# A change to a kernel

A Trainium2 kernel in raw Bass. Each change is traced through the code before it is run; then its result is given, and at the end why.

## The inputs

From the reference program:

~~~python
kernel_name = 'mk_conv_seq_d1_conv_nhwc96_fe286c'
_drawn_inputs = setup_inputs
def setup_inputs(seed: int = 0):
    np.random.seed(seed)
    _w = jnp.asarray
    def _rec_inputs():
        import jax
        import jax.numpy as jnp
        _gk = jax.random.key(seed)
        x = -9.26e-05 + 0.9999 * jax.random.normal(jax.random.fold_in(_gk, 1), (8, 512, 96, 96), jnp.float32)
        return x
    x = _rec_inputs()
    def _L0_conv_setup():
        import jax, jax.numpy as jnp
        import numpy as np
        B, C, H, W = (8, 512, 96, 96)
        CQ = C // 8
        NEG = jnp.float32(1e+30)
        ks = jax.random.split(jax.random.key(seed), 8)
        s = 0.05
        return {'x': jax.random.normal(ks[0], (B, C, H, W), jnp.float32), 'Wq': jax.random.normal(ks[1], (CQ, C), jnp.float32) * s, 'bq': jnp.zeros((CQ,), jnp.float32), 'Wk': jax.random.normal(ks[2], (CQ, C), jnp.float32) * s, 'bk': jnp.zeros((CQ,), jnp.float32), 'Wv': jax.random.normal(ks[3], (C, C), jnp.float32) * s, 'bv': jnp.zeros((C,), jnp.float32), 'gamma': jnp.full((1,), 0.1, jnp.float32)}
    _L0_conv_all = _L0_conv_setup()
    _L0_conv_in = {k: v for k, v in _L0_conv_all.items() if k in ('Wq', 'bq', 'Wk', 'bk', 'Wv', 'bv', 'gamma', )}
    del _L0_conv_all
    return {
        "x": x,
        "L0_conv_Wq": _L0_conv_in["Wq"],
        "L0_conv_bq": _L0_conv_in["bq"],
        "L0_conv_Wk": _L0_conv_in["Wk"],
        "L0_conv_bk": _L0_conv_in["bk"],
        "L0_conv_Wv": _L0_conv_in["Wv"],
        "L0_conv_bv": _L0_conv_in["bv"],
        "L0_conv_gamma": _L0_conv_in["gamma"],
    }
def setup_inputs(seed=0):
    import zlib
    import numpy as np
    out = dict(_drawn_inputs(seed))
    spreads = {'L0_conv_bq': (0.0, 0.321), 'L0_conv_bk': (0.0, 0.8), 'L0_conv_bv': (0.0, 0.8)}
    factors = {}
    for name, (base, spread) in spreads.items():
        noise = np.random.default_rng([zlib.crc32(name.encode()), seed]).standard_normal(out[name].shape)
        drawn = base * np.exp(spread * noise) if base else spread * noise
        out[name] = jnp.asarray(drawn.astype(out[name].dtype))
    for name, factor in factors.items():
        out[name] = (out[name] * factor).astype(out[name].dtype)
    return out
~~~

## The kernel

This version passes the check below. Parts that the changes do not touch are left out, as marked.

~~~python
from contextlib import ExitStack
import concourse.bass as bass
from concourse import mybir
ALU = mybir.AluOpType
ACT = mybir.ActivationFunctionType
AX_X = mybir.AxisListType.X
F32 = mybir.dt.float32
F32R = mybir.dt.float32r
P = 128
N = 96
POS = N * N
ROWS = 4
CP = ROWS * N
CHUNKS = N // ROWS
PAIRS = CHUNKS // 2
TILES = CP // P
SUB = 2
SP_ = SUB * N
SUBS = N // SUB
ERING = 4
GROUP = 4
GROUPS = N // GROUP
RING = 3
TRIPLES = CHUNKS // RING
WIDE = 128
def criss_cross_attention(nc, x, wqk_t, wv_t, bqk, bv, gamma, out):
    B, C = x.shape[0], x.shape[1]
    CT = C // P
    CQ = wqk_t.shape[1] // 2
    assert x.shape[2] == N and x.shape[3] == N and C % P == 0 and 2 * CQ == P and CP % P == 0
    v_dram = nc.dram_tensor("v_scratch", (B, POS, C), F32, kind="Internal").ap()
    kq_dram = nc.dram_tensor("kq_scratch", (B, 2, CQ, POS), F32, kind="Internal").ap()
    e_dram = nc.dram_tensor("e_scratch", (2, B, N, N, N), F32, kind="Internal").ap()
# ... lines 34 to 38 left out
    with ctx:
        def sb(name, shape, dt=F32, at=None):
            return (at or ctx).enter_context(nc.sbuf_tensor(name, shape, dt))
        def sem(name):
            return ctx.enter_context(nc.semaphore(name))
        X = sb("X", [P, CT, POS])
        Wv_hi = sb("Wv_hi", [P, CT, C], F32R)
        Wv_lo = sb("Wv_lo", [P, CT, C], F32R)
        Wqk_hi = sb("Wqk_hi", [P, CT, P], F32R)
        Wqk_lo = sb("Wqk_lo", [P, CT, P], F32R)
        bqk_sb = sb("bqk_sb", [P, 1])
        gamma_sb = sb("gamma_sb", [P, 1])
        kq = sb("kq", [P, 2, SP_])
        E = sb("E", [N, RING * GROUP, N])
        E_rows = E[:, 0:ERING * SUB, :].rearrange("p (e r) n -> p e r n", r=SUB)
        E_cols = E[:, :, :].rearrange("p (e r) n -> p e r n", r=GROUP)
        mx = sb("mx", [N, 2, N])
        zs = sb("zs", [N, 2, N])
        with ExitStack() as s1:
            x_split = sb("x_split", [P, 2, 2, CT, CP], F32R, s1)
            gap = sb("gap", [P, POS - 4 * CT * CP - (TILES + 1) * C], F32, s1)
            v_out = sb("v_out", [P, TILES, C], F32, s1)
            bv_row = sb("bv_row", [P, C], F32, s1)
        with ExitStack() as s2:
            KQ = sb("KQ", [P, POS], F32, s2)
        with ExitStack() as s3:
            V = sb("V", [P, RING, ROWS, C], F32, s3)
            Pe = sb("Pe", [N, RING, ROWS, N], F32, s3)
            Pt = sb("Pt", [P, RING, CP + WIDE - N], F32, s3)
            st = sb("st", [N, 4, N], F32, s3)
            ident = sb("ident", [N, N], F32, s3)
        slot_rows = 2 * CT * CP // N
        gap_rows = (gap.shape[1]) // N
        bank = [ctx.enter_context(nc.psum_tensor(f"bank{i}", [P, 512], F32)) for i in range(8)]
        v_ps, kq_ps, e_ps = bank[0:2], bank[2:4], bank[4:6]
        ce_ps = bank[5:8]
        t_ps, o_ps = bank[2:5], bank[6:8] + bank[0:2]
        consts_in = sem("consts_in")
        kq_padded = sem("kq_padded")
        w_hi_made = sem("w_hi_made")
        w_lo_made = sem("w_lo_made")
# ... lines 80 to 83 left out
        v_summed = sem("v_summed")
# ... lines 85 to 89 left out
        sync_stages = sem("sync_stages")
        kq_in = sem("kq_in")
# ... lines 92 to 97 left out
        c_summed = sem("c_summed")
        c_maxed = sem("c_maxed")
        c_shifted = sem("c_shifted")
        c_exped = sem("c_exped")
        c_masking = sem("c_masking")
        c_masked = sem("c_masked")
        c_stored = [sem(f"c_stored{j}") for j in range(RING)]
        z_summed = sem("z_summed")
        ident_made = sem("ident_made")
        st_turned = sem("st_turned")
        st_step = sem("st_step")
        st_exped = sem("st_exped")
        f_turned = sem("f_turned")
        f_made = sem("f_made")
        v_in = [sem(f"v_in{j}") for j in range(RING)]
        p_in = [sem(f"p_in{j}") for j in range(RING)]
        pads_made = sem("pads_made")
        p_scaled = sem("p_scaled")
        p_turned = sem("p_turned")
        pt_made = sem("pt_made")
        o_summed = sem("o_summed")
        o_added = sem("o_added")
        out_stored = [sem(f"out_stored{j}") for j in range(2)]
        def g_no(b, along, p, c):
            return b * (2 * CHUNKS) + CHUNKS * along + p * RING + c
        START = {x_in[0]: 16, x_in[1]: 16, kq_stored: 16, **{s: 16 for s in v_stored + e_stored + c_stored},
                 out_stored[0]: 16 * PAIRS, out_stored[1]: 16 * PAIRS,
                 kq_evicted: 3, v_evicted: 2, v_summed: TILES + 1, e_shifted: 2, c_shifted: 3, e_summed: 1,
                 c_summed: 2, pt_made: 3, p_turned: 3, o_summed: 2 * ROWS + 1, o_added: 4}
        def past(s, n):
            return n + START[s]
        block = ctx.enter_context(nc.Block())
        @block.sync
        def _(sp):
            for s in (*x_in, *v_stored, kq_stored, *e_stored, *c_stored, *out_stored):
                sp.sem_inc(s, START[s])
            sp.dma_start(X[:, 0, 0:CT * C].rearrange("p (t n) -> p t n", t=CT),
                         wv_t.rearrange("(t p) n -> p t n", p=P)).then_inc(consts_in, 16)
            sp.dma_start(X[:, 1, 0:CT * P].rearrange("p (t n) -> p t n", t=CT),
                         wqk_t.rearrange("(t p) n -> p t n", p=P)).then_inc(consts_in, 16)
            sp.dma_start(bqk_sb[:, :], bqk).then_inc(consts_in, 16)
            sp.dma_start(gamma_sb[:, :], gamma.to_broadcast((P, 1))).then_inc(consts_in, 16)
            sp.wait_ge(w_hi_made, 2)
            sp.wait_ge(w_lo_made, 2)
            def load_x(b, p, c):
                j, n = c % 2, p + c // 2
                sp.wait_ge(x_in[j], past(x_in[j], 16 * (b * PAIRS + n)))
                sp.wait_ge(out_stored[j], past(out_stored[j], 16 * ((b - 1) * PAIRS + n + 1)))
                at = bass.ds((p * 2 + c) * CP, CP)
                sp.dma_start(X[:, :, at], x_v[b, :, :, at]).then_inc(x_in[j], 16)
            def store_v(b, p, c, s):
                sp.wait_ge(v_evicted, past(v_evicted, b * (TILES * CHUNKS) + p * (2 * TILES) + TILES * c + s + 1))
                sp.dma_start(v_dram[b, bass.ds(p * (2 * CP) + (TILES * c + s) * P, P), :], v_out[:, s, :])\
                    .then_inc(v_stored[s], 16)
            def store_kq(b, p, c, v):
                u = 2 * c + v
                sp.wait_ge(kq_evicted, past(kq_evicted, b * SUBS + p * 4 + u + 1))
                sp.dma_start(kq_dram[b, :, :, bass.ds((p * 4 + u) * SP_, SP_)].rearrange("t c n -> c t n"),
                             kq[0:CQ, :, :]).then_inc(kq_stored, 16)
            def store_e(b, p, c, v):
                u = 2 * c + v
                sp.wait_ge(e_exped, b * SUBS + p * 4 + u + 1)
                sp.dma_start(e_dram[1, b, :, bass.ds((p * 4 + u) * SUB, SUB), :], E_rows[:, u % ERING, :, :])\
                    .then_inc(e_stored[u % ERING], 16)
            def load_kq(b, first_row, rows):
                at = slice(first_row * N, (first_row + rows) * N)
                sp.dma_start(KQ[:, at], kq_dram[b, :, :, at].rearrange("t c n -> (t c) n")).then_inc(kq_in, 16)
            def store_c(b, p, c):
                sp.wait_ge(c_masked, b * GROUPS + p * RING + c + 1)
                sp.dma_start(e_dram[0, b, :, bass.ds((p * RING + c) * GROUP, GROUP), :], E_cols[:, c, :, :])\
                    .then_inc(c_stored[c], 16)
            def load_attention(b, along, p, c):
                g = g_no(b, along, p, c)
                at = bass.ds((p * RING + c) * ROWS, ROWS)
                sp.wait_ge(p_turned, past(p_turned, g - 2))
                sp.dma_start(Pe[:, c, :, :], e_dram[along, b, :, at, :]).then_inc(p_in[c], 16)
                sp.wait_ge(o_summed, past(o_summed, (g - 2) * ROWS))
                sp.dma_start(V[0:N, c, :, :], (v_by_row if along else v_by_column)[b, :, at, :])\
                    .then_inc(v_in[c], 16)
            def store_out(b, p, c):
                sp.wait_ge(o_added, past(o_added, (b * (2 * CHUNKS) + CHUNKS + p * 2 + c + 1) * ROWS))
                at = bass.ds((p * 2 + c) * CP, CP)
                sp.dma_start(out_v[b, :, :, at], X[:, :, at]).then_inc(out_stored[c % 2], 16)
            def next_x(b, p, c, drains):
                load_x(b, p, c)
                if drains:
                    store_out(b - 1, p, c + 2)
            def first_stage(b, drains):
                next_x(b, 0, 2, drains)
                sp.wait_ge(o_summed, past(o_summed, b * (2 * CHUNKS * ROWS)))
                sp.dma_start(bv_row[:, :], bv.to_broadcast((P, C))).then_inc(bv_in, 16)
                def stores(p, c, part_of_kq=False):
                    store_kq(b, p, c, 0)
                    store_v(b, p, c, 0)
                    if part_of_kq:
                        load_kq(b, 2 * slot_rows, gap_rows)
                    store_v(b, p, c, 1)
                    store_kq(b, p, c, 1)
                    store_e(b, p, c, 0)
                    store_v(b, p, c, 2)
                    store_e(b, p, c, 1)
# ... lines 199 to 202 left out
                for c in range(5):
                    if c < 3:
                        next_x(b, PAIRS - 3, c + 3, drains and c == 0)
                    stores(PAIRS - 3, c)
                sp.wait_ge(v_summed, past(v_summed, (b + 1) * (TILES * CHUNKS) - TILES))
                sp.sem_inc(sync_stages, 1)
                load_kq(b, 0, slot_rows)
                stores(PAIRS - 1, 1, part_of_kq=True)
            def other_stages(b, last):
                sp.wait_ge(v_summed, past(v_summed, (b + 1) * (TILES * CHUNKS)))
                load_kq(b, slot_rows, slot_rows)
                for s in range(TILES):
                    sp.wait_ge(v_stored[s], past(v_stored[s], (b + 1) * (16 * CHUNKS)))
                sp.sem_inc(sync_stages, 1)
                sp.wait_ge(kq_stored, past(kq_stored, (b + 1) * (16 * SUBS)))
                load_kq(b, 2 * slot_rows + gap_rows, N - 2 * slot_rows - gap_rows)
                with sp.Fori(0, TRIPLES) as p:
                    for c in range(RING):
                        store_c(b, p, c)
                for j in range(ERING):
                    sp.wait_ge(e_stored[j], past(e_stored[j], (b + 1) * (16 * SUBS // ERING)))
                sp.sem_inc(sync_stages, 1)
                for j in range(RING):
                    sp.wait_ge(c_stored[j], past(c_stored[j], (b + 1) * (16 * TRIPLES)))
                sp.sem_inc(sync_stages, 1)
                for c in range(RING):
                    load_attention(b, 0, 0, c)
                with sp.Fori(1, TRIPLES) as p:
                    for c in range(RING):
                        load_attention(b, 0, p, c)
                if last:
                    for c in range(RING):
                        load_attention(b, 1, 0, c)
                    with sp.Fori(0, CHUNKS // (2 * RING) - 1) as p:
                        for c in range(2 * RING):
                            load_attention(b, 1, p * 2 + 1 + c // RING, c % RING)
                            store_out(b, p * RING, c)
                    for c in range(RING):
                        load_attention(b, 1, TRIPLES - 1, c)
                        store_out(b, PAIRS - RING, c)
                    for c in range(RING):
                        store_out(b, PAIRS - RING, RING + c)
                else:
                    with sp.Fori(0, TRIPLES - 1) as p:
                        for c in range(RING):
                            load_attention(b, 1, p, c)
                    for c in range(RING):
                        load_attention(b, 1, TRIPLES - 1, c)
                        if c:
                            store_out(b, 0, c - 1)
                    for c in range(2):
                        next_x(b + 1, 0, c, True)
            for c in range(2):
                load_x(0, 0, c)
            first_stage(0, False)
            with sp.Fori(0, B - 1) as b:
                other_stages(b, False)
                first_stage(b + 1, True)
            other_stages(B - 1, True)
            for j in range(2):
                sp.wait_ge(out_stored[j], past(out_stored[j], 16 * PAIRS * B))
        @block.gpsimd
        def _(pool):
            def split_x(b, p, c):
                pool.wait_ge(x_hi_made, b * CHUNKS + p * 2 + c + 1)
                nc.gpsimd.tensor_tensor(x_split[:, c % 2, 1, :, :], X[:, :, bass.ds((p * 2 + c) * CP, CP)],
                                        x_split[:, c % 2, 0, :, :].bitcast(F32), ALU.subtract)\
                    .then_inc(x_lo_made, 1)
            def mask(b, p, c):
                pool.wait_ge(c_exped, b * GROUPS + p * RING + c + 1)
                pool.sem_inc(c_masking, 1)
                nc.gpsimd.affine_select(out=E_cols[:, c, :, :], in_=E_cols[:, c, :, :], compare_op=ALU.not_equal,
                                        fill=0.0, base=0, pattern=[[0, GROUP], [-1, N]], channel_multiplier=1)\
                    .then_inc(c_masked, 1)
            def scale(b, along, p, c):
                pool.wait_ge(p_in[c], 16 * (b * (2 * TRIPLES) + along * TRIPLES + p + 1))
                f = mx[:, along, bass.ds((p * RING + c) * ROWS, ROWS)].unsqueeze(2).to_broadcast((N, ROWS, N))
                nc.gpsimd.tensor_tensor(Pe[:, c, :, :], Pe[:, c, :, :], f, ALU.mult)\
                    .then_inc(p_scaled, 1)
            with pool.Fori(0, B) as b:
                with pool.Fori(0, PAIRS) as p:
                    for c in range(2):
                        split_x(b, p, c)
                with pool.Fori(0, TRIPLES) as p:
                    for c in range(RING):
                        mask(b, p, c)
                pool.wait_ge(c_summed, past(c_summed, (b + 1) * (2 * GROUPS)))
                pool.sem_inc(c_masking, 1)
                nc.gpsimd.memset(ident[:, :], 0.0).then_inc(ident_made, 1)
                pool.wait_ge(ident_made, b * 2 + 1)
                pool.sem_inc(c_masking, 1)
                nc.gpsimd.affine_select(out=ident[:, :], in_=ident[:, :], compare_op=ALU.not_equal, fill=1.0,
                                        base=0, pattern=[[-1, N]], channel_multiplier=1).then_inc(ident_made, 1)
                nc.gpsimd.memset(V[N:P, 0, :, :], 0.0).then_inc(pads_made, 1)
                pool.wait_ge(f_made, (b + 1) * 2)
                scale(b, 0, 0, 0)
                nc.gpsimd.memset(V[N:P, 1, :, :], 0.0).then_inc(pads_made, 1)
                scale(b, 0, 0, 1)
                nc.gpsimd.memset(V[N:P, 2, :, :], 0.0).then_inc(pads_made, 1)
                scale(b, 0, 0, 2)
                for along in range(2):
                    with pool.Fori(1 - along, TRIPLES) as p:
                        for c in range(RING):
                            scale(b, along, p, c)
        @block.scalar
        def _(act):
            act.sem_inc(kq_evicted, START[kq_evicted])
            act.sem_inc(pt_made, START[pt_made])
            act.wait_ge(consts_in, 64)
            nc.scalar.activation(Wv_hi[:, :, :], X[:, 0, 0:CT * C].rearrange("p (t n) -> p t n", t=CT),
                                 ACT.Copy).then_inc(w_hi_made, 1)
            nc.scalar.activation(Wqk_hi[:, :, :], X[:, 1, 0:CT * P].rearrange("p (t n) -> p t n", t=CT),
                                 ACT.Copy).then_inc(w_hi_made, 1)
            def round_x(b, p, c):
                j, n = c % 2, p + c // 2
                act.wait_ge(x_in[j], past(x_in[j], 16 * (b * PAIRS + n + 1)))
                act.wait_ge(v_summed, past(v_summed, (b * CHUNKS + p * 2 + c - 1) * TILES))
                nc.scalar.activation(x_split[:, j, 0, :, :], X[:, :, bass.ds((p * 2 + c) * CP, CP)], ACT.Copy)\
                    .then_inc(x_hi_made, 1)
            def evict_kq(b, p, c, v):
                u = 2 * c + v
                act.wait_ge(kq_summed, b * CHUNKS + p * 2 + c + 1)
                act.wait_ge(e_summed, past(e_summed, b * SUBS + p * 4 + u))
                act.wait_ge(kq_stored, past(kq_stored, 16 * (b * SUBS + p * 4 + u)))
                for i in range(2):
                    rows = slice(i * CQ, (i + 1) * CQ)
# ... lines 329 to 335 left out
            def gather_q(b, p, c, v):
                u = (p * RING + c) * 2 + v
                act.wait_ge(c_summed, past(c_summed, b * (2 * GROUPS) + u - 1))
                src = KQ[CQ:2 * CQ, :].rearrange("p (h w) -> p w h", w=N)[:, bass.ds(u * 2, 2), :]
                nc.scalar.activation(kq[0:CQ, v, :].rearrange("p (w h) -> p w h", w=2), src, ACT.Copy)\
                    .then_inc(q_gathered, 1)
            def exponentials_c(b, p, c):
                act.wait_ge(c_shifted, past(c_shifted, b * GROUPS + p * RING + c + 1))
                nc.scalar.activation(E_cols[:, c % RING, :, :], E_cols[:, c % RING, :, :], ACT.Exp)\
                    .then_inc(c_exped, 1)
            def copy_turned(b, along, p, c):
                g = g_no(b, along, p, c)
                act.wait_ge(p_turned, past(p_turned, g + 1))
                act.wait_ge(o_summed, past(o_summed, (g - 2) * ROWS))
                nc.scalar.activation(Pt[0:N, c, 0:CP], t_ps[c][0:N, 0:CP], ACT.Copy)\
                    .then_inc(pt_made, 1)
            with act.Fori(0, B) as b:
                act.wait_ge(o_summed, past(o_summed, b * (2 * CHUNKS * ROWS)))
                round_x(b, 0, 0)
                def step(p, c, more):
                    evict_kq(b, p, c, 0)
                    if more:
                        round_x(b, p, c + 1)
                    evict_kq(b, p, c, 1)
                    exponentials(b, p, 2 * c)
                    exponentials(b, p, 2 * c + 1)
                with act.Fori(0, PAIRS - 1) as p:
                    for c in range(2):
                        step(p, c, True)
                for c in range(2):
                    step(PAIRS - 1, c, c == 0)
                act.wait_ge(kq_in, 64 * (b + 1))
                for c in range(RING):
                    for v in range(2):
                        gather_q(b, 0, c, v)
                    if c == RING - 1:
                        exponentials_c(b, 0, 0)
                with act.Fori(0, TRIPLES - 1) as p:
                    for c in range(RING, 2 * RING):
                        for v in range(2):
                            gather_q(b, p, c, v)
                        exponentials_c(b, p, c - 2)
                exponentials_c(b, TRIPLES - 1, 1)
                exponentials_c(b, TRIPLES - 1, 2)
                act.wait_ge(st_step, b * 6 + 3)
                nc.scalar.activation(st[:, 1:3, :], st[:, 1:3, :], ACT.Exp).then_inc(st_exped, 1)
                for along in range(2):
                    with act.Fori(0, TRIPLES) as p:
                        for c in range(RING):
                            copy_turned(b, along, p, c)
        @block.vector
        def _(dve):
            dve.sem_inc(v_evicted, START[v_evicted])
            dve.sem_inc(e_shifted, START[e_shifted])
            dve.sem_inc(c_shifted, START[c_shifted])
            dve.sem_inc(o_added, START[o_added])
            nc.vector.memset(kq[CQ:P, :, :], 0.0).then_inc(kq_padded, 1)
            for hi, lo, slot, n in ((Wv_hi, Wv_lo, 0, CT * C), (Wqk_hi, Wqk_lo, 1, CT * P)):
                dve.wait_ge(w_hi_made, slot + 1)
                nc.vector.tensor_tensor(lo[:, :, :], X[:, slot, 0:n].rearrange("p (t n) -> p t n", t=CT),
                                        hi[:, :, :].bitcast(F32), ALU.subtract).then_inc(w_lo_made, 1)
            def evict_v(b, p, c, s):
                t = TILES * c + s
                dve.wait_ge(v_summed, past(v_summed, b * (TILES * CHUNKS) + p * (2 * TILES) + t + 1))
                dve.wait_ge(v_stored[s], past(v_stored[s], 16 * (b * CHUNKS + p * 2 + c)))
                nc.vector.tensor_tensor(v_out[:, s, :], v_ps[t % 2][:, :], bv_row[:, :], ALU.add)\
                    .then_inc(v_evicted, 1)
# ... lines 403 to 423 left out
            def shift_c(b, p, c):
                ps, m = group_of(p, c)
                dve.wait_ge(c_stored[c % RING], past(c_stored[c % RING], 16 * (b * TRIPLES + p + c // RING)))
                dve.wait_ge(c_maxed, b * GROUPS + p * RING + c + 1)
                nc.vector.tensor_tensor(E_cols[:, c % RING, :, :], ps, m.unsqueeze(2).to_broadcast((N, GROUP, N)),
                                        ALU.subtract).then_inc(c_shifted, 1)
            def sum_c(b, p, c):
                dve.wait_ge(c_masked, b * GROUPS + p * RING + c + 1)
                nc.vector.tensor_reduce(zs[:, 0, bass.ds((p * RING + c) * GROUP, GROUP)], E_cols[:, c % RING, :, :],
                                        AX_X, ALU.add).then_inc(z_summed, 1)
# ... lines 434 to 444 left out
            with dve.Fori(0, B) as b:
                dve.wait_ge(bv_in, 16 * (b + 1))
                def step(p, c):
                    evict_v(b, p, c, 0)
                    evict_v(b, p, c, 1)
                    shift(b, p, 2 * c)
                    evict_v(b, p, c, 2)
                    sum_z(b, p, 2 * c)
                    shift(b, p, 2 * c + 1)
                    sum_z(b, p, 2 * c + 1)
# ... lines 455 to 475 left out
                    shift_c(b, TRIPLES - 2, c - 1)
                sum_c(b, TRIPLES - 1, 0)
                shift_c(b, TRIPLES - 1, 2)
                sum_c(b, TRIPLES - 1, 1)
                sum_c(b, TRIPLES - 1, 2)
                turned = t_ps[0][0:N, 0:2 * N].rearrange("p (k n) -> p k n", k=2)
                steps = b * 6
                dve.wait_ge(st_turned, b + 1)
                dve.wait_ge(z_summed, (b + 1) * (SUBS + GROUPS))
                nc.vector.tensor_tensor(st[:, 0, :], turned[:, 0, :], mx[:, 0, :], ALU.max).then_inc(st_step, 1)
                dve.wait_ge(st_step, steps + 1)
                nc.vector.tensor_tensor(st[:, 1, :], mx[:, 0, :], st[:, 0, :], ALU.subtract).then_inc(st_step, 1)
                nc.vector.tensor_tensor(st[:, 2, :], turned[:, 0, :], st[:, 0, :], ALU.subtract).then_inc(st_step, 1)
                dve.wait_ge(st_exped, b + 1)
                nc.vector.tensor_tensor(st[:, 0, :], st[:, 1, :], zs[:, 0, :], ALU.mult).then_inc(st_step, 1)
                nc.vector.tensor_tensor(st[:, 3, :], turned[:, 1, :], st[:, 2, :], ALU.mult).then_inc(st_step, 1)
                dve.wait_ge(st_step, steps + 5)
                nc.vector.tensor_tensor(st[:, 0, :], st[:, 0, :], st[:, 3, :], ALU.add).then_inc(st_step, 1)
                dve.wait_ge(st_step, steps + 6)
                nc.vector.reciprocal(st[:, 3, :], st[:, 0, :]).then_inc(f_turned, 1)
                dve.wait_ge(f_turned, b * 4 + 1)
                nc.vector.tensor_scalar(st[:, 0, :], st[:, 3, :], gamma_sb[0:N, 0:1], None, ALU.mult)\
                    .then_inc(f_turned, 1)
                dve.wait_ge(f_turned, b * 4 + 2)
                nc.vector.tensor_tensor(st[:, 3, :], st[:, 2, :], st[:, 0, :], ALU.mult).then_inc(f_turned, 1)
                nc.vector.tensor_tensor(mx[:, 0, :], st[:, 1, :], st[:, 0, :], ALU.mult).then_inc(f_made, 1)
                dve.wait_ge(f_turned, b * 4 + 4)
                nc.vector.tensor_copy(mx[:, 1, :], t_ps[1][0:N, 0:N]).then_inc(f_made, 1)
                nc.vector.memset(Pt[N:P, :, :], 0.0).then_inc(pads_made, 1)
                nc.vector.memset(Pt[0:N, :, CP:], 0.0).then_inc(pads_made, 1)
                for along in range(2):
                    if along:
                        dve.wait_ge(o_added, past(o_added, (b * (2 * CHUNKS) + CHUNKS) * ROWS))
                        for c in range(RING):
                            add_attention(b, 1, 0, c)
# ... lines 511 to 514 left out
        def _(pe):
# ... lines 516 to 520 left out
            def project_v(b, p, c, s):
                j, t = c % 2, TILES * c + s
                pe.wait_ge(v_evicted, past(v_evicted, b * (TILES * CHUNKS) + p * (2 * TILES) + t - 1))
                at = slice(s * P, (s + 1) * P)
                for ct in range(CT):
                    for n, (lo, w) in enumerate(((0, Wv_hi), (0, Wv_lo), (1, Wv_hi))):
                        last = nc.tensor.matmul(v_ps[t % 2][:, :], x_split[:, j, lo, ct, at], w[:, ct, :],
                                                start=(ct == 0 and n == 0), stop=(ct == CT - 1 and n == 2))
                last.then_inc(v_summed, 1)
# ... lines 530 to 539 left out
            def row_energies(b, p, c):
                pe.wait_ge(kq_evicted, past(kq_evicted, b * SUBS + p * 4 + c + 1))
                pe.wait_ge(e_shifted, past(e_shifted, b * SUBS + p * 4 + c - 1))
                for r in range(SUB):
                    at = slice(r * N, (r + 1) * N)
                    last = nc.tensor.matmul(e_ps[c % 2][0:N, at], kq[:, 1, at], kq[:, 0, at], start=True, stop=True)
                last.then_inc(e_summed, 1)
            def column_energies(b, p, c):
                pe.wait_ge(c_shifted, past(c_shifted, b * GROUPS + p * RING + c - 2))
                for v in range(2):
                    pe.wait_ge(q_gathered, 2 * (b * GROUPS + p * RING + c) + v + 1)
                    for r in range(2):
                        at = (2 * v + r) * N
                        k = KQ[:, :].rearrange("p (h w) -> p h w", w=N)[:, :, (p * RING + c) * GROUP + 2 * v + r]
                        last = nc.tensor.matmul(ce_ps[c][0:N, at:at + N], kq[:, v, r * N:(r + 1) * N], k,
                                                start=True, stop=True)
                    last.then_inc(c_summed, 1)
            def turn(b, along, p, c):
                g = g_no(b, along, p, c)
                pe.wait_ge(p_scaled, g + 1)
                pe.wait_ge(pt_made, past(pt_made, g - 2))
                for r in range(ROWS):
                    last = nc.tensor.transpose(t_ps[c][0:N, r * N:(r + 1) * N], Pe[:, c, r, :], ident[:, :])
                last.then_inc(p_turned, 1)
            def attend(b, along, p, c):
                g = g_no(b, along, p, c)
                pe.wait_ge(pt_made, past(pt_made, g + 1))
                pe.wait_ge(v_in[c], 16 * (b * (2 * TRIPLES) + along * TRIPLES + p + 1))
                for r in range(ROWS):
                    pe.wait_ge(o_added, past(o_added, g * ROWS + r - 3))
                    for ct in range(CT):
                        last = nc.tensor.matmul(o_ps[r][:, ct * WIDE:(ct + 1) * WIDE],
                                                V[:, c, r, ct * P:(ct + 1) * P], Pt[:, c, r * N:r * N + WIDE],
                                                start=True, stop=True)
                    last.then_inc(o_summed, 1)
            with pe.Fori(0, B) as b:
                pe.wait_ge(o_added, past(o_added, b * (2 * CHUNKS * ROWS)))
                def step(p, c):
                    project_kq(b, p, c)
                    project_v(b, p, c, 0)
                    project_v(b, p, c, 1)
                    row_energies(b, p, 2 * c)
                    project_v(b, p, c, 2)
                    row_energies(b, p, 2 * c + 1)
                for c in range(2):
                    step(0, c)
                with pe.Fori(1, PAIRS) as p:
                    for c in range(2):
                        step(p, c)
                pe.wait_ge(e_shifted, past(e_shifted, (b + 1) * SUBS))
                for c in range(RING):
                    column_energies(b, 0, c)
                with pe.Fori(1, TRIPLES) as p:
                    for c in range(RING):
                        column_energies(b, p, c)
                pe.wait_ge(ident_made, (b + 1) * 2)
                pe.wait_ge(z_summed, (b + 1) * (SUBS + GROUPS))
                nc.tensor.transpose(t_ps[0][0:N, 0:N], mx[:, 1, :], ident[:, :])
                nc.tensor.transpose(t_ps[0][0:N, N:2 * N], zs[:, 1, :], ident[:, :]).then_inc(st_turned, 1)
                pe.wait_ge(f_turned, b * 4 + 3)
                nc.tensor.transpose(t_ps[1][0:N, 0:N], st[:, 3, :], ident[:, :]).then_inc(f_turned, 1)
                pe.wait_ge(pads_made, (b + 1) * 5)
                for along in range(2):
                    turn(b, along, 0, 0)
                    with pe.Fori(0, TRIPLES - 1) as p:
                        for c in range(RING):
                            turn(b, along, p + (c + 1) // RING, (c + 1) % RING)
# ... lines 607 to 611 left out
def kernel(**inputs):
# ... lines 613 to 625 left out
    args = [nc.dram_tensor(f"in_{k}", a.shape, F32, kind="ExternalInput").ap() for k, a in arrays.items()]
    out = nc.dram_tensor("out", w["x"].shape, F32, kind="ExternalOutput").ap()
# ... lines 628 to 631 left out
~~~

## The check

Each version is built for the chip and then run in the instruction-level simulator with its race detector on. The run must end, and the outputs must be finite and agree with the reference within bounds. A version can fail by a data race, a semaphore race, a deadlock, NaN or inf, wrong values, a read of memory that it has not written, or a refusal by the build. The simulator fills memory that was never written with NaN and refuses most reads of bytes that still belong to an earlier tile.

## Change 1, to the kernel above

~~~diff
--- before.py
+++ after.py
@@ -56,23 +56,26 @@
         zs = sb("zs", [N, 2, N])
         with ExitStack() as s1:
             x_split = sb("x_split", [P, 2, 2, CT, CP], F32R, s1)
-            gap = sb("gap", [P, POS - 4 * CT * CP - (TILES + 1) * C], F32, s1)
+            ident_ = sb("ident_", [N, N], F32, s1)
+            gap = sb("gap", [P, POS - 4 * CT * CP - N - (TILES + 1) * C], F32, s1)
             v_out = sb("v_out", [P, TILES, C], F32, s1)
             bv_row = sb("bv_row", [P, C], F32, s1)
         with ExitStack() as s2:
             KQ = sb("KQ", [P, POS], F32, s2)
         with ExitStack() as s3:
             V = sb("V", [P, RING, ROWS, C], F32, s3)
+            ident = sb("ident", [N, N], F32, s3)
             Pe = sb("Pe", [N, RING, ROWS, N], F32, s3)
             Pt = sb("Pt", [P, RING, CP + WIDE - N], F32, s3)
             st = sb("st", [N, 4, N], F32, s3)
-            ident = sb("ident", [N, N], F32, s3)
         slot_rows = 2 * CT * CP // N
+        ident_row = 2 * slot_rows
         gap_rows = (gap.shape[1]) // N
         bank = [ctx.enter_context(nc.psum_tensor(f"bank{i}", [P, 512], F32)) for i in range(8)]
         v_ps, kq_ps, e_ps = bank[0:2], bank[2:4], bank[4:6]
         ce_ps = bank[5:8]
         t_ps, o_ps = bank[2:5], bank[6:8] + bank[0:2]
+        RAW_V, RAW_QK = slice(POS - CT * C, POS), slice(POS - CT * P, POS)
         consts_in = sem("consts_in")
         kq_padded = sem("kq_padded")
         w_hi_made = sem("w_hi_made")
@@ -99,7 +102,7 @@
         c_maxed = sem("c_maxed")
         c_shifted = sem("c_shifted")
         c_exped = sem("c_exped")
-        c_masking = sem("c_masking")
+        pool_passed = sem("pool_passed")
         c_masked = sem("c_masked")
         c_stored = [sem(f"c_stored{j}") for j in range(RING)]
         z_summed = sem("z_summed")
@@ -111,7 +114,8 @@
         f_made = sem("f_made")
         v_in = [sem(f"v_in{j}") for j in range(RING)]
         p_in = [sem(f"p_in{j}") for j in range(RING)]
-        pads_made = sem("pads_made")
+        pt_padded = sem("pt_padded")
+        v_padded = [sem(f"v_padded{j}") for j in range(RING)]
         p_scaled = sem("p_scaled")
         p_turned = sem("p_turned")
         pt_made = sem("pt_made")
@@ -120,6 +124,7 @@
         out_stored = [sem(f"out_stored{j}") for j in range(2)]
         def g_no(b, along, p, c):
             return b * (2 * CHUNKS) + CHUNKS * along + p * RING + c
+        ST_STEPS = 8
         START = {x_in[0]: 16, x_in[1]: 16, kq_stored: 16, **{s: 16 for s in v_stored + e_stored + c_stored},
                  out_stored[0]: 16 * PAIRS, out_stored[1]: 16 * PAIRS,
                  kq_evicted: 3, v_evicted: 2, v_summed: TILES + 1, e_shifted: 2, c_shifted: 3, e_summed: 1,
@@ -131,14 +136,12 @@
         def _(sp):
             for s in (*x_in, *v_stored, kq_stored, *e_stored, *c_stored, *out_stored):
                 sp.sem_inc(s, START[s])
-            sp.dma_start(X[:, 0, 0:CT * C].rearrange("p (t n) -> p t n", t=CT),
+            sp.dma_start(X[:, 0, RAW_V].rearrange("p (t n) -> p t n", t=CT),
                          wv_t.rearrange("(t p) n -> p t n", p=P)).then_inc(consts_in, 16)
-            sp.dma_start(X[:, 1, 0:CT * P].rearrange("p (t n) -> p t n", t=CT),
+            sp.dma_start(X[:, 1, RAW_QK].rearrange("p (t n) -> p t n", t=CT),
                          wqk_t.rearrange("(t p) n -> p t n", p=P)).then_inc(consts_in, 16)
             sp.dma_start(bqk_sb[:, :], bqk).then_inc(consts_in, 16)
             sp.dma_start(gamma_sb[:, :], gamma.to_broadcast((P, 1))).then_inc(consts_in, 16)
-            sp.wait_ge(w_hi_made, 2)
-            sp.wait_ge(w_lo_made, 2)
             def load_x(b, p, c):
                 j, n = c % 2, p + c // 2
                 sp.wait_ge(x_in[j], past(x_in[j], 16 * (b * PAIRS + n)))
@@ -186,11 +189,9 @@
                 next_x(b, 0, 2, drains)
                 sp.wait_ge(o_summed, past(o_summed, b * (2 * CHUNKS * ROWS)))
                 sp.dma_start(bv_row[:, :], bv.to_broadcast((P, C))).then_inc(bv_in, 16)
-                def stores(p, c, part_of_kq=False):
+                def stores(p, c):
                     store_kq(b, p, c, 0)
                     store_v(b, p, c, 0)
-                    if part_of_kq:
-                        load_kq(b, 2 * slot_rows, gap_rows)
                     store_v(b, p, c, 1)
                     store_kq(b, p, c, 1)
                     store_e(b, p, c, 0)
@@ -207,26 +208,42 @@
                 sp.wait_ge(v_summed, past(v_summed, (b + 1) * (TILES * CHUNKS) - TILES))
                 sp.sem_inc(sync_stages, 1)
                 load_kq(b, 0, slot_rows)
-                stores(PAIRS - 1, 1, part_of_kq=True)
+                store_kq(b, PAIRS - 1, 1, 0)
+                store_v(b, PAIRS - 1, 1, 0)
+                load_kq(b, ident_row + 1, gap_rows)
+                store_v(b, PAIRS - 1, 1, 1)
+                store_kq(b, PAIRS - 1, 1, 1)
+                store_e(b, PAIRS - 1, 1, 0)
+                store_v(b, PAIRS - 1, 1, 2)
+                sp.wait_ge(v_summed, past(v_summed, (b + 1) * (TILES * CHUNKS)))
+                sp.sem_inc(sync_stages, 1)
+                load_kq(b, slot_rows, slot_rows)
+                store_e(b, PAIRS - 1, 1, 1)
             def other_stages(b, last):
-                sp.wait_ge(v_summed, past(v_summed, (b + 1) * (TILES * CHUNKS)))
-                load_kq(b, slot_rows, slot_rows)
                 for s in range(TILES):
                     sp.wait_ge(v_stored[s], past(v_stored[s], (b + 1) * (16 * CHUNKS)))
                 sp.sem_inc(sync_stages, 1)
                 sp.wait_ge(kq_stored, past(kq_stored, (b + 1) * (16 * SUBS)))
-                load_kq(b, 2 * slot_rows + gap_rows, N - 2 * slot_rows - gap_rows)
-                with sp.Fori(0, TRIPLES) as p:
+                load_kq(b, ident_row + 1 + gap_rows, N - ident_row - 1 - gap_rows)
+                sp.wait_ge(st_turned, b + 1)
+                load_kq(b, ident_row, 1)
+                with sp.Fori(0, TRIPLES - 1) as p:
                     for c in range(RING):
                         store_c(b, p, c)
+                store_c(b, TRIPLES - 1, 0)
+                sp.wait_ge(c_summed, past(c_summed, (b + 1) * (2 * GROUPS)))
+                sp.sem_inc(sync_stages, 1)
+                load_attention(b, 0, 0, 0)
+                store_c(b, TRIPLES - 1, 1)
+                load_attention(b, 0, 0, 1)
+                store_c(b, TRIPLES - 1, 2)
+                load_attention(b, 0, 0, 2)
                 for j in range(ERING):
                     sp.wait_ge(e_stored[j], past(e_stored[j], (b + 1) * (16 * SUBS // ERING)))
                 sp.sem_inc(sync_stages, 1)
                 for j in range(RING):
                     sp.wait_ge(c_stored[j], past(c_stored[j], (b + 1) * (16 * TRIPLES)))
                 sp.sem_inc(sync_stages, 1)
-                for c in range(RING):
-                    load_attention(b, 0, 0, c)
                 with sp.Fori(1, TRIPLES) as p:
                     for c in range(RING):
                         load_attention(b, 0, p, c)
@@ -246,14 +263,17 @@
                     with sp.Fori(0, TRIPLES - 1) as p:
                         for c in range(RING):
                             load_attention(b, 1, p, c)
-                    for c in range(RING):
-                        load_attention(b, 1, TRIPLES - 1, c)
-                        if c:
-                            store_out(b, 0, c - 1)
-                    for c in range(2):
-                        next_x(b + 1, 0, c, True)
+                    load_attention(b, 1, TRIPLES - 1, 0)
+                    store_out(b, 0, 0)
+                    load_attention(b, 1, TRIPLES - 1, 1)
+                    store_out(b, 0, 1)
+                    next_x(b + 1, 0, 0, True)
+                    load_attention(b, 1, TRIPLES - 1, 2)
+                    next_x(b + 1, 0, 1, True)
             for c in range(2):
                 load_x(0, 0, c)
+            sp.wait_ge(w_hi_made, 2)
+            sp.wait_ge(w_lo_made, 2)
             first_stage(0, False)
             with sp.Fori(0, B - 1) as b:
                 other_stages(b, False)
@@ -270,7 +290,7 @@
                     .then_inc(x_lo_made, 1)
             def mask(b, p, c):
                 pool.wait_ge(c_exped, b * GROUPS + p * RING + c + 1)
-                pool.sem_inc(c_masking, 1)
+                pool.sem_inc(pool_passed, 1)
                 nc.gpsimd.affine_select(out=E_cols[:, c, :, :], in_=E_cols[:, c, :, :], compare_op=ALU.not_equal,
                                         fill=0.0, base=0, pattern=[[0, GROUP], [-1, N]], channel_multiplier=1)\
                     .then_inc(c_masked, 1)
@@ -279,29 +299,33 @@
                 f = mx[:, along, bass.ds((p * RING + c) * ROWS, ROWS)].unsqueeze(2).to_broadcast((N, ROWS, N))
                 nc.gpsimd.tensor_tensor(Pe[:, c, :, :], Pe[:, c, :, :], f, ALU.mult)\
                     .then_inc(p_scaled, 1)
+            def make_ident(times_before):
+                nc.gpsimd.memset(ident[:, :], 0.0).then_inc(ident_made, 1)
+                pool.wait_ge(ident_made, times_before * 2 + 1)
+                pool.sem_inc(pool_passed, 1)
+                nc.gpsimd.affine_select(out=ident[:, :], in_=ident[:, :], compare_op=ALU.not_equal, fill=1.0,
+                                        base=0, pattern=[[-1, N]], channel_multiplier=1).then_inc(ident_made, 1)
+            make_ident(0)
             with pool.Fori(0, B) as b:
                 with pool.Fori(0, PAIRS) as p:
                     for c in range(2):
                         split_x(b, p, c)
-                with pool.Fori(0, TRIPLES) as p:
+                with pool.Fori(0, TRIPLES - 1) as p:
                     for c in range(RING):
                         mask(b, p, c)
+                mask(b, TRIPLES - 1, 0)
                 pool.wait_ge(c_summed, past(c_summed, (b + 1) * (2 * GROUPS)))
-                pool.sem_inc(c_masking, 1)
-                nc.gpsimd.memset(ident[:, :], 0.0).then_inc(ident_made, 1)
-                pool.wait_ge(ident_made, b * 2 + 1)
-                pool.sem_inc(c_masking, 1)
-                nc.gpsimd.affine_select(out=ident[:, :], in_=ident[:, :], compare_op=ALU.not_equal, fill=1.0,
-                                        base=0, pattern=[[-1, N]], channel_multiplier=1).then_inc(ident_made, 1)
-                nc.gpsimd.memset(V[N:P, 0, :, :], 0.0).then_inc(pads_made, 1)
-                pool.wait_ge(f_made, (b + 1) * 2)
-                scale(b, 0, 0, 0)
-                nc.gpsimd.memset(V[N:P, 1, :, :], 0.0).then_inc(pads_made, 1)
-                scale(b, 0, 0, 1)
-                nc.gpsimd.memset(V[N:P, 2, :, :], 0.0).then_inc(pads_made, 1)
-                scale(b, 0, 0, 2)
+                pool.sem_inc(pool_passed, 1)
+                make_ident(b + 1)
+                mask(b, TRIPLES - 1, 1)
+                nc.gpsimd.memset(Pt[0:N, :, CP:], 0.0).then_inc(pt_padded, 1)
+                nc.gpsimd.memset(Pt[N:P, :, :], 0.0).then_inc(pt_padded, 1)
+                mask(b, TRIPLES - 1, 2)
+                nc.gpsimd.memset(V[N:P, 0, :, :], 0.0).then_inc(v_padded[0], 1)
                 for along in range(2):
-                    with pool.Fori(1 - along, TRIPLES) as p:
+                    pool.wait_ge(f_made, b * 2 + along + 1)
+                    pool.sem_inc(pool_passed, 1)
+                    with pool.Fori(0, TRIPLES) as p:
                         for c in range(RING):
                             scale(b, along, p, c)
         @block.scalar
@@ -309,9 +333,9 @@
             act.sem_inc(kq_evicted, START[kq_evicted])
             act.sem_inc(pt_made, START[pt_made])
             act.wait_ge(consts_in, 64)
-            nc.scalar.activation(Wv_hi[:, :, :], X[:, 0, 0:CT * C].rearrange("p (t n) -> p t n", t=CT),
+            nc.scalar.activation(Wv_hi[:, :, :], X[:, 0, RAW_V].rearrange("p (t n) -> p t n", t=CT),
                                  ACT.Copy).then_inc(w_hi_made, 1)
-            nc.scalar.activation(Wqk_hi[:, :, :], X[:, 1, 0:CT * P].rearrange("p (t n) -> p t n", t=CT),
+            nc.scalar.activation(Wqk_hi[:, :, :], X[:, 1, RAW_QK].rearrange("p (t n) -> p t n", t=CT),
                                  ACT.Copy).then_inc(w_hi_made, 1)
             def round_x(b, p, c):
                 j, n = c % 2, p + c // 2
@@ -350,7 +374,7 @@
                 nc.scalar.activation(Pt[0:N, c, 0:CP], t_ps[c][0:N, 0:CP], ACT.Copy)\
                     .then_inc(pt_made, 1)
             with act.Fori(0, B) as b:
-                act.wait_ge(o_summed, past(o_summed, b * (2 * CHUNKS * ROWS)))
+                act.wait_ge(o_summed, past(o_summed, b * (2 * CHUNKS * ROWS) - ROWS))
                 round_x(b, 0, 0)
                 def step(p, c, more):
                     evict_kq(b, p, c, 0)
@@ -364,7 +388,7 @@
                         step(p, c, True)
                 for c in range(2):
                     step(PAIRS - 1, c, c == 0)
-                act.wait_ge(kq_in, 64 * (b + 1))
+                act.wait_ge(kq_in, 16 * 5 * (b + 1))
                 for c in range(RING):
                     for v in range(2):
                         gather_q(b, 0, c, v)
@@ -372,13 +396,17 @@
                         exponentials_c(b, 0, 0)
                 with act.Fori(0, TRIPLES - 1) as p:
                     for c in range(RING, 2 * RING):
-                        for v in range(2):
-                            gather_q(b, p, c, v)
+                        gather_q(b, p, c, 0)
                         exponentials_c(b, p, c - 2)
+                        gather_q(b, p, c, 1)
                 exponentials_c(b, TRIPLES - 1, 1)
                 exponentials_c(b, TRIPLES - 1, 2)
-                act.wait_ge(st_step, b * 6 + 3)
+                act.wait_ge(st_step, b * ST_STEPS + 3)
                 nc.scalar.activation(st[:, 1:3, :], st[:, 1:3, :], ACT.Exp).then_inc(st_exped, 1)
+                for j in (1, 2):
+                    nc.scalar.activation(V[N:P, j, :, :].rearrange("p r c -> p (r c)"),
+                                         kq[N:P, 0, 0:1].to_broadcast((P - N, ROWS * C)), ACT.Copy)\
+                        .then_inc(v_padded[j], 1)
                 for along in range(2):
                     with act.Fori(0, TRIPLES) as p:
                         for c in range(RING):
@@ -390,9 +418,9 @@
             dve.sem_inc(c_shifted, START[c_shifted])
             dve.sem_inc(o_added, START[o_added])
             nc.vector.memset(kq[CQ:P, :, :], 0.0).then_inc(kq_padded, 1)
-            for hi, lo, slot, n in ((Wv_hi, Wv_lo, 0, CT * C), (Wqk_hi, Wqk_lo, 1, CT * P)):
+            for hi, lo, slot, raw in ((Wv_hi, Wv_lo, 0, RAW_V), (Wqk_hi, Wqk_lo, 1, RAW_QK)):
                 dve.wait_ge(w_hi_made, slot + 1)
-                nc.vector.tensor_tensor(lo[:, :, :], X[:, slot, 0:n].rearrange("p (t n) -> p t n", t=CT),
+                nc.vector.tensor_tensor(lo[:, :, :], X[:, slot, raw].rearrange("p (t n) -> p t n", t=CT),
                                         hi[:, :, :].bitcast(F32), ALU.subtract).then_inc(w_lo_made, 1)
             def evict_v(b, p, c, s):
                 t = TILES * c + s
@@ -476,33 +504,31 @@
                     shift_c(b, TRIPLES - 2, c - 1)
                 sum_c(b, TRIPLES - 1, 0)
                 shift_c(b, TRIPLES - 1, 2)
-                sum_c(b, TRIPLES - 1, 1)
-                sum_c(b, TRIPLES - 1, 2)
                 turned = t_ps[0][0:N, 0:2 * N].rearrange("p (k n) -> p k n", k=2)
-                steps = b * 6
+                steps = b * ST_STEPS
                 dve.wait_ge(st_turned, b + 1)
-                dve.wait_ge(z_summed, (b + 1) * (SUBS + GROUPS))
+                dve.wait_ge(c_maxed, (b + 1) * GROUPS)
                 nc.vector.tensor_tensor(st[:, 0, :], turned[:, 0, :], mx[:, 0, :], ALU.max).then_inc(st_step, 1)
                 dve.wait_ge(st_step, steps + 1)
                 nc.vector.tensor_tensor(st[:, 1, :], mx[:, 0, :], st[:, 0, :], ALU.subtract).then_inc(st_step, 1)
                 nc.vector.tensor_tensor(st[:, 2, :], turned[:, 0, :], st[:, 0, :], ALU.subtract).then_inc(st_step, 1)
+                sum_c(b, TRIPLES - 1, 1)
                 dve.wait_ge(st_exped, b + 1)
+                nc.vector.tensor_tensor(st[:, 3, :], turned[:, 1, :], st[:, 2, :], ALU.mult).then_inc(st_step, 1)
+                sum_c(b, TRIPLES - 1, 2)
+                dve.wait_ge(z_summed, (b + 1) * (SUBS + GROUPS))
                 nc.vector.tensor_tensor(st[:, 0, :], st[:, 1, :], zs[:, 0, :], ALU.mult).then_inc(st_step, 1)
-                nc.vector.tensor_tensor(st[:, 3, :], turned[:, 1, :], st[:, 2, :], ALU.mult).then_inc(st_step, 1)
                 dve.wait_ge(st_step, steps + 5)
                 nc.vector.tensor_tensor(st[:, 0, :], st[:, 0, :], st[:, 3, :], ALU.add).then_inc(st_step, 1)
-                dve.wait_ge(st_step, steps + 6)
-                nc.vector.reciprocal(st[:, 3, :], st[:, 0, :]).then_inc(f_turned, 1)
-                dve.wait_ge(f_turned, b * 4 + 1)
-                nc.vector.tensor_scalar(st[:, 0, :], st[:, 3, :], gamma_sb[0:N, 0:1], None, ALU.mult)\
-                    .then_inc(f_turned, 1)
-                dve.wait_ge(f_turned, b * 4 + 2)
-                nc.vector.tensor_tensor(st[:, 3, :], st[:, 2, :], st[:, 0, :], ALU.mult).then_inc(f_turned, 1)
-                nc.vector.tensor_tensor(mx[:, 0, :], st[:, 1, :], st[:, 0, :], ALU.mult).then_inc(f_made, 1)
-                dve.wait_ge(f_turned, b * 4 + 4)
+                nc.vector.tensor_scalar(st[:, 1:3, :], st[:, 1:3, :], gamma_sb[0:N, 0:1], None, ALU.mult)\
+                    .then_inc(st_step, 1)
+                dve.wait_ge(st_step, steps + 7)
+                nc.vector.reciprocal(st[:, 3, :], st[:, 0, :]).then_inc(st_step, 1)
+                dve.wait_ge(st_step, steps + 8)
+                nc.vector.tensor_tensor(mx[:, 0, :], st[:, 1, :], st[:, 3, :], ALU.mult).then_inc(f_made, 1)
+                nc.vector.tensor_tensor(st[:, 0, :], st[:, 2, :], st[:, 3, :], ALU.mult).then_inc(f_turned, 1)
+                dve.wait_ge(f_turned, b * 2 + 2)
                 nc.vector.tensor_copy(mx[:, 1, :], t_ps[1][0:N, 0:N]).then_inc(f_made, 1)
-                nc.vector.memset(Pt[N:P, :, :], 0.0).then_inc(pads_made, 1)
-                nc.vector.memset(Pt[0:N, :, CP:], 0.0).then_inc(pads_made, 1)
                 for along in range(2):
                     if along:
                         dve.wait_ge(o_added, past(o_added, (b * (2 * CHUNKS) + CHUNKS) * ROWS))
@@ -573,33 +599,38 @@
                                                 start=True, stop=True)
                     last.then_inc(o_summed, 1)
             with pe.Fori(0, B) as b:
-                pe.wait_ge(o_added, past(o_added, b * (2 * CHUNKS * ROWS)))
-                def step(p, c):
+                def step(p, c, first=False):
                     project_kq(b, p, c)
+                    if first:
+                        pe.wait_ge(o_added, past(o_added, b * (2 * CHUNKS * ROWS)))
                     project_v(b, p, c, 0)
                     project_v(b, p, c, 1)
                     row_energies(b, p, 2 * c)
                     project_v(b, p, c, 2)
                     row_energies(b, p, 2 * c + 1)
                 for c in range(2):
-                    step(0, c)
+                    step(0, c, first=(c == 0))
                 with pe.Fori(1, PAIRS) as p:
                     for c in range(2):
                         step(p, c)
+                pe.wait_ge(ident_made, (b + 1) * 2)
+                pe.wait_ge(z_summed, b * (SUBS + GROUPS) + SUBS)
+                nc.tensor.transpose(t_ps[0][0:N, 0:N], mx[:, 1, :], ident[:, :])
+                nc.tensor.transpose(t_ps[0][0:N, N:2 * N], zs[:, 1, :], ident[:, :]).then_inc(st_turned, 1)
                 pe.wait_ge(e_shifted, past(e_shifted, (b + 1) * SUBS))
                 for c in range(RING):
                     column_energies(b, 0, c)
                 with pe.Fori(1, TRIPLES) as p:
                     for c in range(RING):
                         column_energies(b, p, c)
-                pe.wait_ge(ident_made, (b + 1) * 2)
-                pe.wait_ge(z_summed, (b + 1) * (SUBS + GROUPS))
-                nc.tensor.transpose(t_ps[0][0:N, 0:N], mx[:, 1, :], ident[:, :])
-                nc.tensor.transpose(t_ps[0][0:N, N:2 * N], zs[:, 1, :], ident[:, :]).then_inc(st_turned, 1)
-                pe.wait_ge(f_turned, b * 4 + 3)
-                nc.tensor.transpose(t_ps[1][0:N, 0:N], st[:, 3, :], ident[:, :]).then_inc(f_turned, 1)
-                pe.wait_ge(pads_made, (b + 1) * 5)
+                pe.wait_ge(ident_made, (b + 2) * 2)
+                pe.wait_ge(f_turned, b * 2 + 1)
+                nc.tensor.transpose(t_ps[1][0:N, 0:N], st[:, 0, :], ident[:, :]).then_inc(f_turned, 1)
                 for along in range(2):
+                    if along == 0:
+                        pe.wait_ge(pt_padded, (b + 1) * 2)
+                        for j in range(RING):
+                            pe.wait_ge(v_padded[j], b + 1)
                     turn(b, along, 0, 0)
                     with pe.Fori(0, TRIPLES - 1) as p:
                         for c in range(RING):
~~~

### Trace

1. The hunks in order.
 - Allocation: `ident_` enters s1 after `x_split`, `gap` shrinks by N, `ident` moves behind `V`. `ident_row`, `RAW_V` and `RAW_QK` are new.
 - Semaphores: `c_masking` becomes `pool_passed`. `pads_made` splits into `pt_padded` and `v_padded[j]`. `ST_STEPS = 8`.
 - Sync: raw weights go to the end of X, and the weight waits move behind two `load_x`. The KQ loads become five, with row 64 behind `st_turned`. The first three `load_attention` interleave with the last `store_c`. The tail order changes.
 - Pool: `make_ident` runs once before the loop and once per batch. Pool now makes the Pt pads and V pad 0, and `scale` waits for `f_made` per direction.
 - Scalar: `round_x` starts one group earlier, gathers interleave, `kq_in` counts 80 per batch, and V pads 1 and 2 are copied from `kq`.
 - Vector: the statistics are reordered, and the Pt memsets go.
 - Tensor: the `o_added` wait moves behind `project_kq`, the two statistics transposes run before the column energies, and the pad waits change.

2. Layout, in fp32 elements of the shared region. `x_split` is 2*2*4*384 = 6144 and V is 3*4*512 = 6144, so `ident_` and `ident` both occupy 6144..6239. That is KQ row 64, and `ident_row` = 2*32 = 64. `gap` is 9216-6144-96-2048 = 928 elements, 6240..7167, so `gap_rows` = 9, rows 65..73 (6240..7103). The last load covers rows 74..95, 22 rows. The five loads cover 32+32+1+9+22 = 96 rows, and 5*16 = 80 agrees with `kq_in`.

3. Do the early X loads overwrite raw weights? Chunks 0 and 1 cover elements 0..767 of every channel tile, while `RAW_V` starts at 7168 and `RAW_QK` at 8704. `next_x(b, 0, 2, ...)` comes after `sp.wait_ge(w_lo_made, 2)`. There is no overlap.

4. Lifetime of `ident`. `make_ident(0)` ends at `ident_made` 2, and the tensor queue waits for (b+1)*2 = 2 at b=0. Row 64 is loaded after `sp.wait_ge(st_turned, b + 1)`, when both transposes have read it. `make_ident(1)` starts after all 48 `c_summed` steps of batch 0. Its inner wait is 1*2+1 = 3, and `pe.wait_ge(ident_made, (b + 2) * 2)` asks for 4. At b=7 the tensor queue's two waits ask for 16 and 18, which also agrees.

5. Do the early statistics transposes hit a live bank? They write `t_ps[0]` = bank 2, which is `kq_ps[0]`. The wait is `z_summed` >= b*72+48. The last row sum follows an exponential, a shift, a row energy and a `kq_evicted`, so the projection banks have been evicted. Column energies use banks 5, 6 and 7, so bank 2 keeps its result for the vector reads. Lines of `sum_z` and of the end of the stage are left out; the printed `step` places `sum_z` in it.

6. Early attention loads. `load_attention(b, 0, 0, 0)` follows the full `c_summed`, so KQ is no longer read. Its `e_dram` source came from `store_c(b,0,0)`. The last column energy waits for shifted groups through index 20, and each shift waits for the store three groups back, which covers groups 0 to 2. V's DRAM source is covered by the `v_stored` waits. Loads 1 and 2 read groups in the same covered range.

7. Pads. Pt occupies 7392..8639 and is written by Pool after `c_summed`. V pads 1 and 2 are written after the Exp on `st`, which follows `c_maxed` at 24 per batch. The source `kq[N:P, 0, 0:1]` is zero from `memset(kq[CQ:P, :, :], 0.0)`; `gather_q` writes only `kq[0:CQ]`, while the write lines of `evict_kq` are left out. SBUF to SBUF from partition 96 is legal for ScalarE.

8. Statistics counts. Steps are max 1, subtracts 2 and 3, product 4, product 5, add 6, gamma 7, reciprocal 8, so `ST_STEPS` = 8 holds. The Exp waits for 3. Add and gamma wait for 5. Reciprocal waits for 7, and the final products wait for 8. `f_turned` is incremented once by vector and once by tensor, so 2b+1 and 2b+2 are right. `turned` is last read by product 4, before the `f_turned` wait that precedes any new write to bank 2.

9. Bank 3 needs the same check. The tensor queue writes the turned factor with `nc.tensor.transpose(t_ps[1][0:N, 0:N], st[:, 0, :], ident[:, :])`. Vector reads it with `nc.vector.tensor_copy(mx[:, 1, :], t_ps[1][0:N, 0:N]).then_inc(f_made, 1)`, making `f_made` 2b+2. Who next writes `t_ps[1]`, and does that writer wait for the copy?

10. The next writer is printed: after `turn(b, along, 0, 0)` the loop's first trip issues `turn(b, 0, 0, 1)`, four transposes into `t_ps[1]` = bank 3, columns 0..383. At b=0 its waits are `p_scaled` >= 2 and `pt_made` >= 3-1 = 2, met by the start value 3. Scales 0 and 1 on Pool wait for `p_in` and `pool.wait_ge(f_made, b * 2 + along + 1)`, which is 1 here. Value 1 comes from the `mx[:, 0, :]` product, issued before the copy. Nothing in that chain needs value 2.

11. Could another wait close it? `pt_padded` comes from Pool before the `f_made` wait. `v_padded[0]` comes from Pool, and `v_padded[1]` and `[2]` from ScalarE after `st_exped`. `ident_made` is Pool's. `f_turned` 2b+1 precedes the copy. None comes from vector work behind the copy.
 The old text had two closures: `pool.wait_ge(f_made, (b + 1) * 2)` before scale 0, and `pe.wait_ge(pads_made, (b + 1) * 5)`, which counted two vector memsets behind the copy. Both are gone. Even an `attend` of group 0 would ask `o_added` for at most 0 past its start at b=0, so left-out lines of `attend` calls cannot close it on this trip.

12. The Trainium skill's page on PSUM says that a TensorE write and a VectorE access in one bank and quadrant at the same time raise a collision, and that such accesses need a semaphore guard by bank. Here even the same bytes are shared. Timing may usually let the copy finish first, but no wait establishes this.

13. Remaining places. `round_x(b,0,0)` writes elements 0..1535, V slot 0, while the last unfinished group uses slot 2 (4096..6143). `round_x(b,0,1)` reaches slot 2, but follows `evict_kq`, whose `kq_summed` wait needs a projection queued behind the last `attend`; matmuls complete in order. The moved `o_added` wait still precedes `project_v` into banks 0 and 1. Tail loads and stores ask only for earlier `x_in`, `out_stored`, `p_turned`, `o_summed` and `o_added` values, so no cycle appears.

14. Weighing: layout, counts and the ident lifetime hold. The one fault is the unordered pair on bank 3, the vector copy of the turned factor against `turn(b, 0, 0, 1)`, present from batch 0. The forecast is a data race report; the values would probably be right if timing favours the copy.

Verdict before the run: it fails with a data race (chance of passing: 10 in 100).

### Result

The version failed with a data race.

~~~text
PsumBankConflict: PSUM bank conflict (core 0): PE WRITE(bank3) and the earlier DVE READ(bank3) both use PSUM bank 3, partitions 0-31, and nothing orders them: the earlier instruction is DVE instruction #302 and engine PE is only synchronized with DVE instructions through #301.
Prior Instruction I-3395 : DVE TensorCopy wait:S[f_turned]>=R[DVE_tmp_3392] out=[dt.float32@mx_set+96:[[192, 96], [1, 96]]] in=[dt.float32@bank3_set:[[512, 96], [1, 96]]]  update:S[f_made]++1
Current Instruction I-4350 :  PE Matmult wait:S[pt_made]>=R[PE_tmp_4346] out=[dt.float32@bank3_set:[[512, 96], [1, 96]]] in=[dt.float32@ident_set:[[96, 96], [1, 96]], dt.float32@Pe_set+384:[[1152, 96], [1, 96]]] start_tensor_calc=True stop_tensor_calc=True is_transpose=True tile_size=(128, 128) tile_position=(0, 0) 
~~~

## Trying a fix

Steps 9 to 11 already found this fault. DVE #302 is the TensorCopy of bank3 into `mx[:, 1, :]`; PE's transpose of `Pe_set+384` is `turn(b, 0, 0, 1)`. PE is ordered only behind DVE #301. It has to wait for `f_made` 2b+2 before turning.

~~~diff
--- before.py
+++ after.py
@@ -629,4 +629,5 @@
                 for along in range(2):
                     if along == 0:
+                        pe.wait_ge(f_made, (b + 1) * 2)
                         pe.wait_ge(pt_padded, (b + 1) * 2)
                         for j in range(RING):
~~~

The vector copy is the second `f_made` increment of each batch, so the new wait orders it before every write of `turn` to bank 3. The copy needs only `f_turned` 2b+2, which comes from the transpose already queued ahead of the wait, so no cycle arises. The next batch increments `f_made` only after this wait. A second fault hidden in the early loads or in left-out lines is the remaining risk, and it looks smaller than the evidence for passing. Chance of passing: 80 in 100.

The patched version passed the check.

The run confirms that the missing `f_made` wait was the only fault the check reports; the patched version was not run on a chip. The patch cures it with slightly more order than needed: `turn(b, 0, 0, 0)` writes bank 2 and now waits for the copy too, so that overlap is given up. By the code, the same wait behind that call, for `along == 0`, would do; that placement is not run. Everything else of the change stays.

## Why change 1 failed

The deciding rule, in the message and on the Trainium skill's PSUM page, is that accesses of two engines to one bank and quadrant must be ordered. Before the change, `pool.wait_ge(f_made, (b + 1) * 2)` and the `pads_made` wait supplied that order. On a chip an overlap raises `PSUM_COLLISION` and can corrupt the read. Both also use the same bytes, so a copy that came after the turn would read turned values of `Pe` in place of the factor. Whether either happens there is not run.

The trace in hindsight. The forecast was right, by the real cause. Steps 9 to 11 decided it, and they hold. Recounted and confirmed: 6144 + 96 + 928 + 2048 = 9216, five loads covering 96 rows, eight `st_step` increments, and `pt_made` 3 - 1 = 2. Step 5 leaned on the unseen `sum_z` and stage end, and step 7 on the unseen write lines of `evict_kq`. The patched version keeps the early transposes, the early attention loads and the pad copy from `kq`, so its pass settles those doubts for the simulator. Step 14's remark that values would probably be right is not run.

To carry over. When one wait for a total is split into waits per direction, and memsets move to another engine, list each access that the old counts covered, in PSUM and in SBUF. Then check that the next conflicting access of another engine is still ordered behind it, by a wait for that access itself or for something that completes only after it. In PSUM, any two accesses of different engines to one bank and quadrant conflict, two reads included.
